# A change to a kernel

A Trainium2 kernel in raw Bass. Each change is traced through the code before it is run; then its result is given, and at the end why.

## The inputs

The reference program's inputs, by name, type and shape:

~~~text
x: float32 [3125, 256]
src: int32 [100000]
dst: int32 [100000]
edge_weight: float32 [100000]
L0_gnn_W: float32 [2, 256, 256]
L0_gnn_attn_l: float32 [2, 256]
L0_gnn_attn_r: float32 [2, 256]
L0_gnn_bias: float32 [2, 256]
L0_ffn_Wg: float32 [256, 8]
L0_ffn_bg: float32 [8]
L0_ffn_W1: float32 [8, 256, 512]
L0_ffn_b1: float32 [8, 512]
L0_ffn_W2: float32 [8, 512, 256]
L0_ffn_b2: float32 [8, 256]
L1_ffn_W_gat: float32 [256, 16]
L1_ffn_att_src: float32 [4, 4]
L1_ffn_att_dst: float32 [4, 4]
L1_ffn_b_gat: float32 [16]
L1_ffn_ln_gamma: float32 [16]
L1_ffn_ln_beta: float32 [16]
L1_ffn_W1: float32 [4, 256, 512]
L1_ffn_b1: float32 [4, 512]
L1_ffn_W2: float32 [4, 512, 256]
L1_ffn_b2: float32 [4, 256]
L1_ffn_edge_index: int32 [2, 65536]
L2_gnn_W_nb: float32 [256, 256]
L2_gnn_b_nb: float32 [256]
L2_gnn_W_self: float32 [256, 256]
L2_gnn_b_self: float32 [256]
L2_ffn_router_w1: float32 [256, 128]
L2_ffn_router_b1: float32 [128]
L2_ffn_router_w2: float32 [128, 6]
L2_ffn_router_b2: float32 [6]
L2_ffn_expert_w1: float32 [6, 256, 256]
L2_ffn_expert_b1: float32 [6, 256]
L2_ffn_expert_w2: float32 [6, 256, 256]
L2_ffn_expert_b2: float32 [6, 256]
L2_ffn_expert_w3: float32 [6, 256, 256]
L2_ffn_expert_b3: float32 [6, 256]
L3_gnn_W: float32 [256, 8, 32]
L3_gnn_att_src: float32 [8, 32]
L3_gnn_att_dst: float32 [8, 32]
L3_gnn_bias: float32 [256]
L3_ffn_router_w: float32 [8, 256]
L3_ffn_w1: float32 [8, 256, 256]
L3_ffn_b1: float32 [8, 256]
L3_ffn_w2: float32 [8, 256, 256]
L3_ffn_b2: float32 [8, 256]
~~~

## The kernel

This version passes the check below. Parts that the changes do not touch are left out, as marked.

~~~python
from contextlib import ExitStack, contextmanager
import concourse.bass as bass
from concourse import mybir
ALU = mybir.AluOpType
ACT = mybir.ActivationFunctionType
F32 = mybir.dt.float32
I32 = mybir.dt.int32
BF16 = mybir.dt.bfloat16
U32 = mybir.dt.uint32
AX = mybir.AxisListType.X
P = 128
D = 256
KT = D // P
LN_EPS = 1e-5
SLOPE = 0.2
U = 5
# ... lines 17 to 21 left out
HALO = 64
# ... lines 23 to 37 left out
    def sb(self, name, shape, dt=F32):
        return self.stack.enter_context(self.nc.sbuf_tensor(f"{self.name}_{name}", shape, dt))
    def sem(self, name):
        s = self.nc.alloc_semaphore(f"{self.name}_{name}")
        self.sems.append(s)
        return s
# ... lines 44 to 54 left out
        sb = lambda n, shape: stack.enter_context(nc.sbuf_tensor(f"{name}_{n}", shape, F32))
# ... lines 56 to 68 left out
        self.eng, self.sem, self.n = eng, sem, 0
# ... lines 70 to 73 left out
    def add(self, ins):
        self.n += 1
        ins.then_inc(self.sem, 1)
    def join(self):
        self.eng.wait_ge(self.sem, self.n)
# ... lines 79 to 81 left out
def when(eng, c, sem, value):
    eng.wait_ge(sem, value)
    eng.sem_inc(c.passed, 1)
# ... lines 85 to 102 left out
        self.keys = nc.dram_tensor(f"{tag}_keys", (1, P * c.NT), F32, kind="Internal").ap()
        self.ranked = nc.dram_tensor(f"{tag}_ranked", (P * c.NT, 4), I32, kind="Internal").ap()
    def allot(self, st, NT):
        sb = lambda n, shape, dt=F32: st.sb(f"{self.tag}_{n}", shape, dt)
        sem = lambda n: st.sem(f"{self.tag}_{n}")
# ... lines 108 to 111 left out
        self.info, self.mine = sb("info", [P, NT, 4], I32), sb("mine", [P, NT, 4], I32)
# ... lines 113 to 120 left out
        self.at, self.at_i = sb("at", [P, NT]), sb("at_i", [P, NT], I32)
# ... lines 122 to 131 left out
        self.asked, self.filled, self.emptied = (sem(n) for n in ("asked", "filled", "emptied"))
# ... lines 133 to 135 left out
def build_graphs(nc, c, m, g, weight, weights_main, wide_row, setting, x):
    NT = c.NT
    HALF = 7
    FLIP = (2, 7)
    F, FG = m.F, g.F
# ... lines 141 to 143 left out
    first, second = (nc.dram_tensor(f"main_{n}", (P * F + HALO, 2), I32, kind="Internal").ap() for n in ("first", "second"))
    ranks = nc.dram_tensor("gate_ranks", (P * NT, 1), I32, kind="Internal").ap()
    with stage(nc, "graphs") as st:
        sb, sem = st.sb, st.sem
# ... lines 148 to 162 left out
        ordered, apart, descents = (sb(n, [P, 1]) for n in ("ordered", "apart", "descents"))
# ... lines 164 to 191 left out
        ps = c.psum
# ... lines 193 to 765 left out
def prepare(nc, c, name, src, weights, width, norm=True, bias=None, attend=None, transposed=False,
            hidden=None, rows=None, own=None, xn_rows=False, scores=None, neighbours=None, keep_xt=False, add=False, ready=None, lead=False, place=None, kept_rows=None, keep_xn=False, row_bias=None, rectify=False, plus=None, xn_to=None, ahead=None, extremes=None):
    NB = c.NT // U
    H = attend[0] if attend else 0
# ... lines 770 to 776 left out
    with stage(nc, name) as st:
        sb, sem = st.sb, st.sem
# ... lines 779 to 781 left out
        xt = sb("xt", [P, 2, U, D]) if not keep_xt else None
        out_rows = sb("rows", [P, c.NT, row_width]) if rows is not None and kept_rows is None else None
# ... lines 784 to 794 left out
        chain_sem, loaded, weighed, flipped_w = (sem(n) for n in ("chain", "loaded", "weighed", "flipped_w"))
        varied, rooted, normed, flipped, turned = (sem(n) for n in ("varied", "rooted", "normed", "flipped", "turned"))
        multiplied, taken, evacuated = (sem(n) for n in ("multiplied", "taken", "evacuated"))
        stored, spread, hidden_in, hidden_out = (sem(n) for n in ("stored", "spread", "hidden_in", "hidden_out"))
        warmed, warm = sb("warmed", [P, 1]), sem("warm")
        ps = c.psum
# ... lines 801 to 1044 left out
def count_neighbours(nc, c, name, table, base_row, counts):
    PAIRS, HI, SUBS = (c.NT + 1) // 2, c.NT, 8
# ... lines 1047 to 1053 left out
    with stage(nc, name) as st:
        sb, sem = st.sb, st.sem
# ... lines 1056 to 1063 left out
        base_f, size = sb("base_f", [1, c.NT + 1]), sb("size", [1, 2 * (PAIRS + 1)])
# ... lines 1065 to 1067 left out
        chain_sem, sized, spread, known = (sem(n) for n in ("chain", "sized", "spread", "known"))
        idx_in, taken, listed, flipped, copied = (sem(n) for n in ("idx_in", "taken", "listed", "flipped", "copied"))
        marked, used, emptied = ([sem(f"{n}_{a}") for a in "ab"] for n in ("marked", "used", "emptied"))
# ... lines 1071 to 1073 left out
        ps = c.psum
# ... lines 1075 to 1095 left out
        with nc.Block() as block:
# ... lines 1097 to 1138 left out
            def _(act):
                def copy(q):
                    when(act, c, flipped, q + 1)
                    act.activation(turned[:, bass.ds((q % 2) * (2 * P), 2 * P)], ps[:, 4, 0:2 * P], ACT.Copy).then_inc(copied, 1)
                def evict(i, s):
# ... lines 1144 to 1146 left out
                    act.activation(out, ps[:, 2 * a:2 * a + 2, 0:J * HI].rearrange("p t (d h) -> p t h d", h=HI), ACT.Copy).then_inc(emptied[a], 1)
# ... lines 1148 to 1158 left out
                with act.Fori(0, trips_n) as e:
                    when(act, c, flipped_x, e + 1)
                    act.activation(turned[:, 0:2 * P], ps[:, 4, 0:2 * P], ACT.Copy).then_inc(copied_x, 1)
            @block.tensor
            def _(pe):
# ... lines 1164 to 1166 left out
                pe.matmul(ps[:, 6, 0:(PAIRS + 1) * 3], c.ones[0:1, :], wide[:, :, :].rearrange("o i k -> o (i k)"), start=True, stop=True).then_inc(spread, 1)
# ... lines 1168 to 1193 left out
                for a in range(2):
                    pe.wait_ge(emptied[a], PAIRS * HALF + 1)
# ... lines 1196 to 1203 left out
            def _(dve):
                ch = Chain(dve, chain_sem)
                for a in range(2):
                    dve.sem_inc(emptied[a], 1)
# ... lines 1208 to 1220 left out
                dve.wait_ge(spread, 1)
# ... lines 1222 to 1275 left out
                with dve.Fori(0, trips_n) as e:
# ... lines 1277 to 1298 left out
                        ch.restart()
                    dve.sem_inc(added_x, 1)
# ... lines 1301 to 1307 stand in the diff
    NG = (c.NT + G - 1) // G
    LAST, COLS = c.NT - (NG - 1) * G, NG * G
# ... lines 1310 to 1312 left out
    assert HI == Q * QH and COLS == c.NT + 1
    with stage(nc, name) as st:
        sb, sem = st.sb, st.sem
# ... lines 1316 to 1322 stand in the diff
        upper, lower, top = (sb(n, [P, 1]) for n in ("upper", "lower", "top"))
        er, z, m, self_w, self_low = (sb(n, [P, COLS]) for n in ("er", "z", "m", "self_w", "self_low"))
        factors = sb("factors", [P, 6, COLS])
        den, ref = sb("den", [P, COLS]), sb("ref", [P, COLS])
        has, now, rden = (sb(n, [P, G]) for n in ("has", "now", "rden"))
        fade, mix = sb("fade", [P, 2, G]), sb("mix", [P, 2, G])
        warmed, warm = sb("warmed", [P, 1]), sem("warm")
# ... lines 1330 to 1338 stand in the diff
        own = own_rows[:, :].rearrange("p (t w) -> p t w", w=RW)
        half = lambda n: bass.ds(n % 2, 1)
        chunk = lambda q: w[:, q * QH:(q + 1) * QH, :].rearrange("p h d -> p (h d)")
# ... lines 1342 to 1349 stand in the diff
        def bands_of(eng):
            eng.wait_ge(known, 1)
            return eng.value_load(bands_i[0:1, 0:1], min_val=1, max_val=1 << 16)
        with nc.Block() as block:
            @block.sync
            def _(sp):
# ... lines 1356 to 1359 left out
                sp.dma_start(all_rows[:, 0:whole, :], rows[0:whole * P, :].rearrange("(t p) w -> p t w", p=P)).then_inc(loaded, 16)
                sp.dma_start(all_rows[0:c.N - whole * P, whole, :], rows[whole * P:c.N, :]).then_inc(loaded, 16)
                for q in range(Q):
                    sp.sem_inc(counts_in[q], 16)
                bands = bands_of(sp)
                with sp.Fori(0, bands) as b:
                    with sp.Fori(0, NG) as g:
                        for q in range(Q):
                            when(sp, c, weighed, (b * NG + g) * Q + (q + 1))
                            when(sp, c, counts_in[q], (b * NG + g) * 16 + 16)
                            sp.dma_start(held_of(b * NG + g, q),
                                         counts[bass.ds(g * P, P), q * (QH * W):(q + 1) * (QH * W)]).then_inc(counts_in[q], 16)
            @block.gpsimd
# ... lines 1373 to 1409 stand in the diff
                    act.activation(fade[:, :, :], fade[:, :, :], ACT.Exp).then_inc(scaled, 1)
                def older(b, g, size):
                    when(act, c, factored, b * NG + g + 1)
                    for k in range(size):
# ... lines 1414 to 1429 stand in the diff
                    for k in range(2):
                        when(act, c, apart, b * 2 + k + 1)
                        part = factors[:, 2:6, :] if k == 0 else factors[:, 0:2, :]
# ... lines 1433 to 1440 stand in the diff
                        group(b, g)
                    group(b, NG - 1, last=True)
                    fades(b, NG - 1)
                    older(b, NG - 1, LAST)
# ... lines 1445 to 1462 stand in the diff
                        when(pe, c, finished, n + 1)
                    when(pe, c, weighed, n * Q + (q + 1) + 2 * Q)
# ... lines 1465 to 1490 stand in the diff
                    group(b, NG - 1, last=True)
            @block.vector
            def _(dve):
                ch = Chain(dve, chain_sem)
                dve.memset(warmed[:, :], 0.0).then_inc(warm, 1)
                ch.add(dve.memset(all_rows[:, whole, :], 0.0))
                ch(dve.memset(all_el[:, whole:whole + 1], 0.0))
                dve.sem_inc(cleared, 1)
                dve.sem_inc(weighed, 2 * Q)
                dve.sem_inc(joined, 2)
# ... lines 1501 to 1529 left out
                if clear:
                    dve.wait_ge(emptied, 1)
                bands = dve.value_load(bands_i[0:1, 0:1], min_val=1, max_val=1 << 16)
                def within(flags, distance):
                    ch(dve.tensor_scalar(flags, distance, upper[:, :], None, ALU.is_le))
                    ch.add(dve.scalar_tensor_tensor(flags, distance, lower[:, :], flags, ALU.is_gt, ALU.mult))
                def arguments(b):
# ... lines 1537 to 1539 left out
                    ch.add(dve.tensor_scalar(factors[:, B, :], z[:, :], KEPT, 0.0, ALU.mult, ALU.min))
                    ch.add(dve.tensor_scalar(factors[:, DD, :], z[:, :], -KEPT, 0.0, ALU.mult, ALU.min))
                    ch(dve.tensor_scalar(factors[:, SA, :], own_far[:, :], upper[:, :], 0.0, ALU.subtract, ALU.min))
                    ch(dve.tensor_scalar(factors[:, SC, :], factors[:, SA, :], SLOPE, None, ALU.mult))
                    dve.sem_inc(apart, 1)
                    within(own_inside[:, :], own_far[:, :])
                    when(dve, c, raised, b * 2 + 1)
                    ch.add(dve.tensor_tensor(self_w[:, :], factors[:, SA, :], factors[:, B, :], ALU.mult))
# ... lines 1548 to 1554 stand in the diff
                    ch(dve.tensor_scalar(factors[:, C, :], factors[:, A, :], SLOPE, None, ALU.mult))
                    dve.sem_inc(apart, 1)
                    within(inside[:, :], far[:, :])
                    when(dve, c, raised, b * 2 + 2)
# ... lines 1559 to 1565 stand in the diff
                        dve.tensor_tensor(chunk(q), chunk(q), low_of(n * Q + q), ALU.max).then_inc(joined, 1)
                        return
# ... lines 1568 to 1574 stand in the diff
                    when(dve, c, joined, n * Q + (q + 3))
                    when(dve, c, counts_in[q], n * 16 + 32)
                    dve.tensor_tensor(chunk(q), chunk(q), held_of(n, q), ALU.mult).then_inc(weighed, 1)
                def compare(b, g, size):
# ... lines 1579 to 1586 stand in the diff
                    ch(dve.tensor_tensor(fade[:, 1, 0:size], m[:, mine], now_, ALU.subtract))
                    ch.add(dve.tensor_scalar(fade[:, :, :], fade[:, :, :], 0.0, None, ALU.min))
                    ch(dve.tensor_copy(ref[:, mine], now_))
                    dve.sem_inc(lowered, 1)
                def factor(b, g, size):
                    n = b * NG + g
# ... lines 1593 to 1625 stand in the diff
                    weigh(b, g, 4)
                with dve.Fori(0, bands) as b:
                    ch.restart()
                    arguments(b)
                    group(b, 0, first=True)
# ... lines 1631 to 1634 left out
                    compare(b, NG - 1, LAST)
                    factor(b, NG - 1, LAST)
                    blend(b, NG - 1, LAST)
# ... lines 1638 to 1641 left out
def attend_features(nc, c, name, counts, base_row, rows, own, neighbours, ends, out):
    HI, G, Q = c.NT, 2, 5
    QH, W = HI // Q, G * P
    NG = (c.NT + G - 1) // G
# ... lines 1646 to 1648 left out
    state = nc.dram_tensor(f"{name}_state", (NG * G * P, ST), F32, kind="Internal").ap()
    with stage(nc, name) as st:
        sb, sem = st.sb, st.sem
# ... lines 1652 to 1657 left out
        diag = dist[:, 0:1, :].rearrange("p o (k n) -> p (o k) n", n=P)
# ... lines 1659 to 1661 left out
        levels, level, turnover, cut = (sb(n, [P, k]) for n, k in (("levels", 1), ("level", 1), ("turnover", 1), ("cut", 2)))
        seen, mine = sb("seen", [P, 2, G, ST]), sb("mine", [P, 2, G, D])
        top, scale, whole_sum, has = sb("top", [P, G, D]), sb("scale", [P, G, D]), sb("sums", [P, G, 2 * D]), sb("has", [P, G, D])
# ... lines 1665 to 1669 left out
        ended, flipped, gapped, gap_flipped, squared, spread = (sem(n) for n in ("ended", "flipped", "gapped", "gap_flipped", "squared", "spread"))
        deep, deepened = sem("deep"), sem("deepened")
        apart, raised, ready, multiplied = (sem(n) for n in ("apart", "raised", "ready", "multiplied"))
        leading, high_part, rest, mid_part, cast, chosen = (sem(n) for n in ("leading", "high_part", "rest", "mid_part", "cast", "chosen"))
        seen_in, lowered, scaled, finished, stored = (sem(n) for n in ("seen_in", "lowered", "scaled", "finished", "stored"))
        ps = c.psum
        def bands_of(eng):
            eng.wait_ge(known, 1)
            return eng.value_load(bands_i[0:1, 0:1], min_val=1, max_val=1 << 16)
# ... lines 1679 to 1685 left out
        with nc.Block() as block:
            @block.sync
            def _(sp):
                def rows_back(q):
                    last = min((q + 1) * QH, whole)
                    for k, target in enumerate((score_rows, feature_rows)):
                        sp.dma_start(target[:, q * QH:last, :],
                                     rows[q * QH * P:last * P, k * D:(k + 1) * D].rearrange("(t p) w -> p t w", p=P)).then_inc(rows_in[q], 16)
# ... lines 1694 to 1701 left out
                bands = bands_of(sp)
                with sp.Fori(0, bands) as b:
                    def loads(b, g, n):
                        for q in range(Q):
                            n = (b * NG + g) * Q + q
                            when(sp, c, cast, n + 1)
                            sp.dma_start(stage_of(n), counts[bass.ds(g * P, P), q * (QH * W):(q + 1) * (QH * W)]).then_inc(counts_in[q], 16)
# ... lines 1709 to 1715 left out
            def _(pool):
                pool.wait_ge(begun, 16)
                pool.sem_inc(finished, 2)
                bands = bands_of(pool)
# ... lines 1720 to 1731 left out
            def _(act):
# ... lines 1733 to 1735 left out
                bands = bands_of(act)
                with act.Fori(0, bands) as b:
                    def parts(q):
                        span = slice(q * QH, (q + 1) * QH)
                        when(act, c, leading, b * Q + (q + 1))
                        act.activation(table[:, 0, span, :], whole_rows[:, :, :], ACT.Copy).then_inc(high_part, 1)
                        when(act, c, rest, b * Q + (q + 1))
                        act.activation(table[:, 1, span, :], whole_rows[:, :, :], ACT.Copy).then_inc(mid_part, 1)
                        if q + 1 < Q:
                            when(act, c, apart, b * Q + (q + 2))
                            act.activation(dist[:, :, :], dist[:, :, :], ACT.Exp).then_inc(raised, 1)
                    def counted(g, q):
                        n = (b * NG + g) * Q + q
                        when(act, c, counts_in[q], (b * NG + g) * 16 + 16)
                        act.activation(stage_of(n), stage_of(n), ACT.Relu, scale=-1.0, bias=cut[:, 0:1]).then_inc(chosen, 1)
                        when(act, c, multiplied, n + 1)
                        when(act, c, chosen, n + 1)
                        act.activation(count[:, q * QH:(q + 1) * QH, :].rearrange("p h d -> p (h d)"), stage_of(n), ACT.Relu,
                                       scale=-1.0, bias=cut[:, 1:2]).then_inc(cast, 1)
                    when(act, c, apart, b * Q + 1)
                    act.activation(dist[:, :, :], dist[:, :, :], ACT.Exp).then_inc(raised, 1)
# ... lines 1757 to 1759 left out
                    def group(b, g, n):
# ... lines 1761 to 1765 left out
                        act.activation(scale[:, 0:n, :], scale[:, 0:n, :], ACT.Exp).then_inc(scaled, 1)
# ... lines 1767 to 1776 left out
            def _(pe):
                pe.sem_inc(multiplied, Q)
                pe.wait_ge(deep, 1)
                pe.matmul(ps[:, 7, 0:1], c.ones[0:1, :], deepest[:, 1:2], start=True, stop=True).then_inc(deepened, 1)
# ... lines 1781 to 1786 left out
                pe.transpose(ps[0:1, 5, 0:P], gap[:, 0:1], c.ident[:, :]).then_inc(gap_flipped, 1)
                pe.wait_ge(squared, 1)
                pe.matmul(ps[:, 6, 0:D], c.ones[:, :], diag[:, :, :].rearrange("p k n -> p (k n)"), start=True, stop=True).then_inc(spread, 1)
                bands = bands_of(pe)
                with pe.Fori(0, bands) as b:
                    def products(b, g, n):
                        for q in range(Q):
# ... lines 1794 to 1804 left out
                            ins.then_inc(multiplied, 1)
                    groups(pe, b, products)
            @block.vector
            def _(dve):
# ... lines 1809 to 1849 left out
                dve.wait_ge(spread, 1)
# ... lines 1851 to 1857 left out
                bands = dve.value_load(bands_i[0:1, 0:1], min_val=1, max_val=1 << 16)
                over = lambda tile, n: tile.unsqueeze(1).broadcast_to([P, n, D])
                with dve.Fori(0, bands) as b:
                    ch.restart()
                    def differences(q):
                        mine = score_rows[:, q * QH:(q + 1) * QH, :]
# ... lines 1864 to 1938 left out
def attend_heads_beside_experts(nc, c, name, table, base_row, rows, H, bias, tiny, router, w_in, b_in, w_out, b_out, out):
    DH = D // H
    VW = H * (DH + 1)
    RW = D + H
    E, HT = w_in.shape[0], w_in.shape[2] // P
    G = 4
    SIZES = (1,) + (G,) * ((c.NT - 1) // G)
# ... lines 1946 to 1948 left out
    with stage(nc, name) as st:
        sb, sem = st.sb, st.sem
# ... lines 1951 to 1962 left out
        xt = sb("xt", [P, G, KT, P])
# ... lines 1964 to 1974 left out
        ps = c.psum
# ... lines 1976 to 1978 left out
        def tiles(eng, tile, step):
# ... lines 1980 to 1993 left out
            last = len(SIZES) - 1
# ... lines 1995 to 2002 left out
        with nc.Block() as block:
# ... lines 2004 to 2150 left out
            def _(dve):
# ... lines 2152 to 2161 left out
                spread = lambda ap, n: ap.unsqueeze(2).broadcast_to([P, H, n])
# ... lines 2163 to 2292 left out
def attend_beside_experts(nc, c, name, table, base_row, step_rows, rows, own_rows, bias, tiny, place, agg, ahead, y):
    H, DH = 4, 4
    VW = H * DH
    RW = VW + 2 * H
    E, HT = ahead.E, ahead.HT
    C = U
# ... lines 2299 to 2304 left out
    by_gate = nc.dram_tensor(f"{name}_by_gate", (c.NT * P, VW), F32, kind="Internal").ap()
    with stage(nc, name) as st:
        sb, sem = st.sb, st.sem
# ... lines 2308 to 2317 left out
        both, part = sb("both", [P, H + VW]), sb("part", [P, VW])
# ... lines 2319 to 2327 left out
        shifted, weighed, closed, kept, placed = (sem(n) for n in ("shifted", "weighed", "closed", "kept", "placed"))
        product, hidden, used, emptied, y_out = (sem(n) for n in ("product", "hidden", "used", "emptied", "y_out"))
        ps = c.psum
        xt = c.xt[:, :].rearrange("p (t k n) -> p t k n", k=KT, n=P)
# ... lines 2332 to 2566 left out
def combine(nc, c, name, y, E):
    C = U
# ... lines 2569 to 2571 left out
        sb, sem = st.sb, st.sem
# ... lines 2573 to 2605 left out
class WeightRows:
    def __init__(self, st, c, setting, t, room=ENTRY):
        sb = st.sb
# ... lines 2609 to 2612 left out
        self.at, self.at_i = sb("set_at", [P, 1]), sb("set_at_i", [P, 1], I32)
# ... lines 2614 to 2617 left out
        self.last = setting.entries.shape[0] - 1
# ... lines 2619 to 2629 left out
    def clear(self, dve, ch):
        c, t, at, at_i = self.c, self.t, self.at, self.at_i
# ... lines 2632 to 2688 left out
def gate(nc, c, name, E, mode, agg=None, gamma=None, beta=None):
    NT = c.NT
    with stage(nc, name) as st:
        sb, sem = st.sb, st.sem
# ... lines 2693 to 2695 left out
        if agg is not None:
            W = 16
# ... lines 2698 to 2703 left out
        with nc.Block() as block:
# ... lines 2705 to 2710 left out
            def _(dve):
                ch = Chain(dve, chain_sem)
                if agg is not None:
                    a3 = agg[:, :].rearrange("p (t w) -> p t w", w=16)
                    sp16 = lambda ap: ap.unsqueeze(2).broadcast_to([P, NT, 16])
                    across = lambda ap: ap.unsqueeze(1).broadcast_to([P, NT, 16])
# ... lines 2717 to 2787 left out
def route_experts(nc, c, name, E, two_softmax, func, layers, routed, done, setting=None):
    inner, (w_last, b_last) = layers[:-1], layers[-1]
    C = 2
    W = C * P
    NT, NL = c.NT, len(inner)
# ... lines 2793 to 2797 left out
    Q, PART, HI = 2 * NT, 10, C * (most + 1)
# ... lines 2799 to 2801 left out
    with stage(nc, name) as st:
        sb, sem = st.sb, st.sem
        s, t1, oh1, oh2, both, rank, cum_a, cum_b = (sb(n, [P, NT, E]) for n in ("s", "t1", "oh1", "oh2", "both", "rank", "cum_a", "cum_b"))
# ... lines 2805 to 2813 left out
        xin, xt, y = sb("xin", [P, C, D]), sb("xt", [P, KT, W]), sb("y", [P, C, D])
# ... lines 2815 to 2824 left out
        marked, scaled, joined, pointed, finished = (sem(n) for n in ("marked", "scaled", "joined", "pointed", "finished"))
# ... lines 2826 to 2832 left out
        ps = c.psum
# ... lines 2834 to 2848 left out
        with nc.Block() as block:
# ... lines 2850 to 2969 left out
            def _(dve):
# ... lines 2971 to 3029 left out
                for k in range(PARTS):
                    mine = slice(k * PART, (k + 1) * PART)
                    if k >= 2:
                        dve.wait_ge(joined, k - 1)
# ... lines 3034 to 3041 left out
                dve.wait_ge(joined, PARTS)
# ... lines 3043 to 3095 left out
                for t in range(NT if two_softmax else 0):
# ... lines 3097 to 3099 left out
                    for weight, rows in ((w1, c.xt), (w2, got)):
                        mine = rows[:, t * D:(t + 1) * D]
                        ch(dve.scalar_tensor_tensor(target, mine, weight[:, t:t + 1], target, ALU.mult, ALU.add))
                ch.join()
def gnn_transformer_kernel(nc, a, out):
    c = Core()
    c.N = a["x"].shape[0]
    c.NT = -(-c.N // P)
    NT = c.NT
    rows_of = lambda w: nc.dram_tensor(f"rows_{w}_{nc.next_id()}", (c.N, w), F32, kind="Internal").ap()
    own_of = lambda w: nc.dram_tensor(f"own_{w}_{nc.next_id()}", (NT * P, w), F32, kind="Internal").ap()
# ... lines 3111 to 3114 left out
    with ExitStack() as ctx:
        def sb(name, shape, dt=F32):
            return ctx.enter_context(nc.sbuf_tensor(name, shape, dt))
        c.x = sb("x", [P, NT * D])
        c.xt = sb("xt", [P, NT * D])
# ... lines 3120 to 3123 left out
        c.ident, c.before, c.ones = sb("ident", [P, P]), sb("before", [P, P]), sb("ones", [P, P])
# ... lines 3125 to 3127 left out
        c.psum = ctx.enter_context(nc.psum_tensor("ps", [P, 8, 512], F32))
# ... lines 3129 to 3133 left out
        c.first = sb("first", [P, 2, 2])
        wide_row = sb("wide_row", [1, 1], I32)
        table_main = nc.dram_tensor("table_main", (blocks_of(E_main, in_main) * P * in_main[0], 1), I32, kind="Internal").ap()
        counts = nc.dram_tensor("counts", (-(-NT // 2) * P, NT * 2 * P), F32, kind="Internal").ap()
# ... lines 3138 to 3143 left out
        entries_of = lambda name, F: nc.dram_tensor(name, (P * F // SLOTS, ENTRY), I32, kind="Internal").ap()
        entries_main, weights_main, entries_gate = (entries_of(*v) for v in (("entries_main", F_main), ("weights_main", F_main), ("entries_gate", F_gate)))
        with stage(nc, "begin") as st:
            counted, filled = (st.sem(n) for n in ("counted", "filled"))
            ids_i = st.sb("ids_i", [P, NT], I32)
            with nc.Block() as block:
# ... lines 3150 to 3156 left out
                def _(pool):
                    pool.iota(iota_i[:, :], pattern=[[1, D]], base=0, channel_multiplier=0).then_inc(counted, 1)
                    pool.iota(ids_i[:, :], pattern=[[P, NT]], base=0, channel_multiplier=1).then_inc(counted, 1)
                    pool.memset(c.ident[:, :], 0.0).then_inc(filled, 1)
                    pool.memset(c.before[:, :], 1.0).then_inc(filled, 1)
                    pool.wait_ge(filled, 2)
                    pool.affine_select(out=c.ident[:, :], in_=c.ident[:, :], compare_op=ALU.not_equal, fill=1.0,
                                       base=0, pattern=[[-1, P]], channel_multiplier=1)
                    pool.affine_select(out=c.before[:, :], in_=c.before[:, :], compare_op=ALU.is_gt, fill=0.0,
                                       base=0, pattern=[[1, P]], channel_multiplier=-1)
        setting.entries, setting.weights = entries_main, weights_main
        gate_src, gate_dst = a["L1_ffn_edge_index"][0, :], a["L1_ffn_edge_index"][1, :]
        main_graph = Graph(nc, c, "main", a["dst"], a["src"], E_main, F_main, 14, NT, table_main, base_main, entries_main, in_main)
        gate_graph = Graph(nc, c, "gate", gate_dst, gate_src, E_gate, F_gate, 16, 2 * NT, table_gate, base_gate, entries_gate, in_gate, steps_gate)
# ... lines 3171 to 3183 stand in the diff
        y = nc.dram_tensor("l1_y", (4, NT * P, D), F32, kind="Internal").ap()
        rows, own = rows_of(16 + 8), own_of(16 + 8)
        flat = lambda v: v.rearrange("h d -> (h d)")
# ... lines 3187 to 3195 left out
        rows, own = rows_of(2 * D), own_of(2 * D)
        with nc.sbuf_tensor("l2_ends", [P, 2, D], F32) as ends:
            prepare(nc, c, "l2p", c.x, (a["L2_gnn_W_self"], a["L2_gnn_W_nb"]), 2 * D, transposed=True,
                    bias=[(0, a["L2_gnn_b_self"]), (D, a["L2_gnn_b_nb"])], rows=rows, own=own, xn_rows=True, neighbours=c.xt, extremes=ends)
# ... lines 3200 to 3205 left out
        rows = rows_of(D + 8)
# ... lines 3207 to 3226 left out
~~~

## The check

Each version is built for the chip and then run in the instruction-level simulator with its race detector on. The run must end, and the outputs must be finite and agree with the reference within bounds. A version can fail by a data race, a semaphore race, a deadlock, NaN or inf, wrong values, a read of memory that it has not written, or a refusal by the build. The simulator fills memory that was never written with NaN and refuses most reads of bytes that still belong to an earlier tile. The race detector takes semaphore waits and drains, with what follows from them, as order. Queue order serves between TensorE's matmuls and transposes, except in the row-tile case below; on another engine it does not order a compute instruction's write after an earlier compute instruction's read, whatever the distance. It also counts as data races, when nothing orders them, two engines on one PSUM bank and 32-partition quadrant, reads included; two matmuls from different row tiles of one tiling mode into one bank and quadrant; and two Pool instructions in which different Q7 cores both read or both write the same 16 partitions, the cores being counted from each operand's start partition. A wait on an engine's compute instruction covers its earlier compute instructions. Most reads of SBUF or PSUM bytes last written under another tensor's name are refused, padding included.

## Change 1, to the kernel above

~~~diff
--- before.py
+++ after.py
@@ -1301,7 +1301,7 @@
                     when(dve, c, settled, e + 2)
                     ch(dve.tensor_copy(where_i[:, :], where[:, :]))
                     dve.sem_inc(told, 1)
-def attend_dense(nc, c, name, counts, rows, own_rows, out, clear):
+def attend_dense(nc, c, name, counts, rows, own_rows, out, clear, per_tile):
     RW = D + 2
     HI, G, Q = c.NT, 2, 5
     QH, W = HI // Q, G * P
@@ -1316,7 +1316,10 @@
         all_rows, all_el = sb("all_rows", [P, HI, RW]), sb("all_el", [P, HI])
         held = sb("held", [P, 2, HI, W])
         w, low = sb("w", [P, HI, W]), sb("low", [P, 2, QH * W])
-        diag, self_d = sb("diag", [P, 2 * G, P]), sb("self_d", [P, G, P])
+        diag = sb("diag", [P, 2 * G, P])
+        tall, across = sb("tall", [2 * COLS, P]), sb("across", [P, 2, 2, W])
+        rows_turned, rows_out, rows_kept, across_in = (sem(n) for n in ("rows_turned", "rows_out", "rows_kept", "across_in"))
+        own_mix, all_den = sb("own_mix", [P, G]), sb("all_den", [P, G])
         far, own_far, inside, own_inside, under = (sb(n, [P, COLS]) for n in ("far", "own_far", "inside", "own_inside", "under"))
         ends, ends_t, ends_d, spans = sb("ends", [P, 2]), sb("ends_t", [2, 1]), sb("ends_d", [2, 2]), sb("spans", [P, 3])
         gap, bands_i = sb("gap", [1, 1]), sb("bands_i", [1, 1], I32)
@@ -1330,9 +1333,9 @@
         chain_sem, cleared, loaded, known = (sem(n) for n in ("chain", "cleared", "loaded", "known"))
         counts_in = [sem(f"counts_in_{q}") for q in range(Q)]
         ended, ended_t, ended_d, el_in = sem("ended"), sem("ended_t"), sem("ended_d"), sem("el_in")
-        apart, raised, selfed, cut, emptied = (sem(n) for n in ("apart", "raised", "selfed", "cut", "emptied"))
-        diagonal, spread, selves, lifted, joined = (sem(n) for n in ("diagonal", "spread", "selves", "lifted", "joined"))
-        weighed, multiplied, summed = (sem(n) for n in ("weighed", "multiplied", "summed"))
+        apart, raised, cut, emptied = (sem(n) for n in ("apart", "raised", "cut", "emptied"))
+        diagonal, spread, lifted, joined = (sem(n) for n in ("diagonal", "spread", "lifted", "joined"))
+        weighed, multiplied = (sem(n) for n in ("weighed", "multiplied"))
         lowered, scaled, factored, faded, finished = (sem(n) for n in ("lowered", "scaled", "factored", "faded", "finished"))
         ps = c.psum
         A, C, B, DD, SA, SC = range(6)
@@ -1342,8 +1345,9 @@
         low_of = lambda n: low[:, half(n), :].rearrange("p o n -> p (o n)")
         low_at = lambda n, h: low[:, half(n), h * W:(h + 1) * W].rearrange("p o n -> p (o n)")
         held_of = lambda n, q: held[:, half(n), q * QH:(q + 1) * QH, :].rearrange("p o h d -> p (o h d)")
-        spread_of = lambda n, a, b: ps[:, bass.ds(4 + n % 2, 1), a:b].rearrange("p o n -> p (o n)")
-        spread_too = lambda n: ps[:, bass.ds(6 + n % 2, 1), 0:W].rearrange("p o n -> p (o n)")
+        spread_now = ps[:, 4, :]
+        spread_of = lambda n, which, first: (spread_now[:, which * W:(which + 1) * W] if first else
+                                             across[:, bass.ds(n % 2, 1), which, :].rearrange("p o n -> p (o n)"))
         sums_of = lambda n, k, size: ps[:, bass.ds((n % 2) * G + k, 1), 0:size].rearrange("p o n -> p (o n)")
         dens_of = lambda n, size: ps[:, bass.ds((n % 2) * G, size), D:D + 1].rearrange("p k n -> p (k n)")
         out_of = lambda g, k: out[:, bass.ds((g * G + k) * D, D)]
@@ -1373,37 +1377,46 @@
             def _(pool):
                 if clear:
                     pool.memset(out[:, :], 0.0).then_inc(emptied, 1)
+                bands = bands_of(pool)
+                with pool.Fori(0, bands) as b:
+                    when(pool, c, rows_kept, b * 16 + 16)
+                    with pool.Fori(1, NG) as g:
+                        n = b * NG + g
+                        when(pool, c, weighed, n * Q + Q)
+                        pool.dma_start(across[:, bass.ds(n % 2, 1), :, :].rearrange("p o k w -> p (o k) w"),
+                                       bass.AP(per_tile.tensor, g * W, [[0, P], [COLS * P, 2], [1, W]])).then_inc(across_in, 16)
             @block.scalar
             def _(act):
                 act.wait_ge(warm, 1)
                 act.activation(warmed[:, :], warmed[:, :], ACT.Exp)
                 bands = bands_of(act)
-                def diagonals(b, g):
+                def diagonals(b):
+                    for k in range(G):
+                        act.activation(diag[:, k, :], c.ident[:, :], ACT.Copy, scale=factors[:, B, k:k + 1])
+                    for k in range(G):
+                        ins = act.activation(diag[:, G + k, :], c.ident[:, :], ACT.Copy, scale=factors[:, DD, k:k + 1])
+                    ins.then_inc(diagonal, 1)
+                def keep_rows(b):
+                    when(act, c, rows_turned, b + 1)
+                    when(act, c, rows_kept, b * 16)
+                    act.activation(tall[:, :], ps[0:2 * COLS, 5, 0:P], ACT.Copy).then_inc(rows_out, 1)
+                    when(act, c, rows_out, b + 1)
+                    act.dma_start(per_tile.rearrange("(r p) -> r p", p=P), tall[:, :]).then_inc(rows_kept, 16)
+                def lift(b, g, q, first):
                     n = b * NG + g
-                    when(act, c, spread, n + 1)
-                    for k in range(G):
-                        act.activation(diag[:, k, :], c.ident[:, :], ACT.Copy, scale=factors[:, B, bass.ds(g * G + k, 1)])
-                    for k in range(G):
-                        ins = act.activation(diag[:, G + k, :], c.ident[:, :], ACT.Copy, scale=factors[:, DD, bass.ds(g * G + k, 1)])
-                    ins.then_inc(diagonal, 1)
-                def own_diagonals(b, g, size):
-                    when(act, c, summed, b * NG + g + 1)
-                    for k in range(size):
-                        ins = act.activation(self_d[:, k, :], c.ident[:, :], ACT.Copy, scale=self_w[:, bass.ds(g * G + k, 1)])
-                    ins.then_inc(selves, 1)
-                def lift(b, g, q):
-                    n = b * NG + g
-                    if q == 0:
-                        when(act, c, spread, n + 2)
+                    if q == 0 and first:
+                        when(act, c, spread, b + 1)
+                    if q == 0 and not first:
+                        when(act, c, across_in, (b * (NG - 1) + g) * 16)
                     when(act, c, joined, n * Q + (q + 1))
                     for h in range(QH):
                         at = q * QH + h
-                        ins = act.activation(low_at(n * Q + q, h), spread_of(n, W, 2 * W), ACT.Copy, scale=factors[:, C, at:at + 1])
+                        ins = act.activation(low_at(n * Q + q, h), spread_of(n, 1, first), ACT.Copy, scale=factors[:, C, at:at + 1])
                     if q not in BY_VECTOR:
                         when(act, c, multiplied, n * Q + (q + 1))
                         for h in range(QH):
                             at = q * QH + h
-                            ins = act.activation(w[:, at, :], spread_of(n, 0, W), ACT.Copy, scale=factors[:, A, at:at + 1])
+                            ins = act.activation(w[:, at, :], spread_of(n, 0, first), ACT.Copy, scale=factors[:, A, at:at + 1])
                     ins.then_inc(lifted, 1)
                 def fades(b, g):
                     when(act, c, lowered, b * NG + g + 1)
@@ -1414,16 +1427,13 @@
                         ins = act.activation(out_of(g, k), out_of(g, k), ACT.Copy, scale=mix[:, 0, k:k + 1])
                     ins.then_inc(faded, 1)
                 def group(b, g, first=False, last=False):
-                    lift(b, g, 0)
-                    lift(b, g, 1)
-                    lift(b, g, 2)
-                    if not last:
-                        diagonals(b, g + 1)
-                    lift(b, g, 3)
+                    lift(b, g, 0, first)
+                    lift(b, g, 1, first)
+                    lift(b, g, 2, first)
+                    lift(b, g, 3, first)
                     if not first:
                         fades(b, g - 1)
-                    lift(b, g, 4)
-                    own_diagonals(b, g, LAST if last else G)
+                    lift(b, g, 4, first)
                     if not first:
                         older(b, g - 1, G)
                 with act.Fori(0, bands) as b:
@@ -1433,8 +1443,8 @@
                         act.activation(part, part, ACT.Exp).then_inc(raised, 1)
                         if k == 0:
                             when(act, c, raised, b * 2 + 1)
-                            diagonals(b, 0)
-                    when(act, c, selfed, b + 1)
+                            diagonals(b)
+                            keep_rows(b)
                     when(act, c, cut, b + 1)
                     group(b, 0, first=True)
                     with act.Fori(1, NG - 1) as g:
@@ -1445,18 +1455,16 @@
             @block.tensor
             def _(pe):
                 pe.sem_inc(multiplied, Q)
-                pe.sem_inc(spread, 1)
-                pe.sem_inc(summed, 1)
                 pe.wait_ge(ended, 1)
                 pe.transpose(ps[0:2, 7, 0:P], ends[:, :], c.ident[:, :]).then_inc(ended_t, 1)
                 pe.wait_ge(ended_d, 1)
                 pe.matmul(ps[:, 7, P:P + 2], c.ones[0:2, :], ends_d[:, :], start=True, stop=True).then_inc(ended_t, 1)
                 bands = bands_of(pe)
-                def spreads(b, g):
-                    n = b * NG + g
-                    when(pe, c, diagonal, n + 1)
-                    pe.matmul(spread_of(n, 0, 2 * W), c.ones[:, :], diag[:, :, :].rearrange("p k n -> p (k n)"), start=True, stop=True)
-                    pe.matmul(spread_too(n), c.ones[:, :], diag[:, 0:G, :].rearrange("p k n -> p (k n)"), start=True, stop=True).then_inc(spread, 1)
+                def spreads(b):
+                    when(pe, c, raised, b * 2 + 1)
+                    pe.transpose(ps[0:2 * COLS, 5, 0:P], factors[:, B:DD + 1, :].rearrange("p k t -> p (k t)"), c.ident[:, :]).then_inc(rows_turned, 1)
+                    when(pe, c, diagonal, b + 1)
+                    pe.matmul(spread_now, c.ones[:, :], diag[:, :, :].rearrange("p k n -> p (k n)"), start=True, stop=True).then_inc(spread, 1)
                 def products(b, g, q, size):
                     n = b * NG + g
                     if q == 0:
@@ -1465,26 +1473,17 @@
                     for k in range(size):
                         for h in range(QH):
                             at = q * QH + h
-                            ins = pe.matmul(sums_of(n, k, D + 1), w[:, at, k * P:(k + 1) * P], all_rows[:, at, 1:RW], start=(at == 0), stop=False)
+                            ins = pe.matmul(sums_of(n, k, D + 1), w[:, at, k * P:(k + 1) * P], all_rows[:, at, 1:RW], start=(at == 0), stop=(at == HI - 1))
                     ins.then_inc(multiplied, 1)
-                def own_products(b, g, size):
-                    n = b * NG + g
-                    when(pe, c, selves, n + 1)
-                    for k in range(size):
-                        ins = pe.matmul(sums_of(n, k, D + 1), self_d[:, k, :], own_rows[:, bass.ds((g * G + k) * RW + 1, D + 1)], start=False, stop=True)
-                    ins.then_inc(summed, 1)
                 def group(b, g, last=False):
                     size = LAST if last else G
                     products(b, g, 0, size)
                     products(b, g, 1, size)
-                    if not last:
-                        spreads(b, g + 1)
                     products(b, g, 2, size)
                     products(b, g, 3, size)
                     products(b, g, 4, size)
-                    own_products(b, g, size)
                 with pe.Fori(0, bands) as b:
-                    spreads(b, 0)
+                    spreads(b)
                     pe.wait_ge(loaded, 32)
                     with pe.Fori(0, NG - 1) as g:
                         group(b, g)
@@ -1548,7 +1547,6 @@
                     ch(dve.tensor_tensor(self_low[:, :], factors[:, SC, :], factors[:, DD, :], ALU.mult))
                     ch(dve.tensor_tensor(self_w[:, :], self_w[:, :], self_low[:, :], ALU.max))
                     ch(dve.tensor_tensor(self_w[:, :], self_w[:, :], own_inside[:, :], ALU.mult))
-                    dve.sem_inc(selfed, 1)
                     dve.wait_ge(el_in, 32)
                     ch(dve.tensor_scalar(far[:, 0:HI], all_el[:, :], spans[:, 0:1], None, ALU.subtract))
                     ch(dve.tensor_scalar(factors[:, A, :], far[:, :], upper[:, :], 0.0, ALU.subtract, ALU.min))
@@ -1559,7 +1557,7 @@
                     ch.join()
                     ch(dve.tensor_tensor(factors[:, A:C + 1, :], factors[:, A:C + 1, :], inside[:, :].unsqueeze(1).broadcast_to([P, 2, COLS]), ALU.mult))
                     dve.sem_inc(cut, 1)
-                def join(b, g, q):
+                def join(b, g, q, first):
                     n = b * NG + g
                     when(dve, c, lifted, n * Q + (q + 1))
                     if q not in BY_VECTOR:
@@ -1568,7 +1566,7 @@
                     when(dve, c, multiplied, n * Q + (q + 1))
                     for h in range(QH):
                         at = q * QH + h
-                        ins = dve.scalar_tensor_tensor(w[:, at, :], spread_too(n), factors[:, A, at:at + 1], low_at(n * Q + q, h), ALU.mult, ALU.max)
+                        ins = dve.scalar_tensor_tensor(w[:, at, :], spread_of(n, 0, first), factors[:, A, at:at + 1], low_at(n * Q + q, h), ALU.mult, ALU.max)
                     ins.then_inc(joined, 1)
                 def weigh(b, g, q):
                     n = b * NG + g
@@ -1579,8 +1577,9 @@
                     n = b * NG + g
                     mine = bass.ds(g * G, size)
                     has_, now_ = has[:, 0:size], now[:, 0:size]
-                    when(dve, c, summed, n + 2)
-                    ch(dve.tensor_scalar(has_, dens_of(n, size), 0.0, 0.5, ALU.is_gt, ALU.subtract))
+                    when(dve, c, multiplied, n * Q + 2 * Q)
+                    ch(dve.tensor_tensor(all_den[:, 0:size], dens_of(n, size), self_w[:, mine], ALU.add))
+                    ch(dve.tensor_scalar(has_, all_den[:, 0:size], 0.0, 0.5, ALU.is_gt, ALU.subtract))
                     ch(dve.scalar_tensor_tensor(now_, has_, -2.0 * START, m[:, mine], ALU.mult, ALU.min))
                     ch(dve.tensor_tensor(now_, now_, ref[:, mine], ALU.max))
                     ch.add(dve.tensor_tensor(fade[:, 0, 0:size], ref[:, mine], now_, ALU.subtract))
@@ -1593,33 +1592,38 @@
                     mine = bass.ds(g * G, size)
                     when(dve, c, scaled, n + 1)
                     ch.add(dve.tensor_tensor(mix[:, 0, 0:size], den[:, mine], fade[:, 0, 0:size], ALU.mult))
-                    ch(dve.tensor_tensor(mix[:, 1, 0:size], dens_of(n, size), fade[:, 1, 0:size], ALU.mult))
+                    ch(dve.tensor_tensor(mix[:, 1, 0:size], all_den[:, 0:size], fade[:, 1, 0:size], ALU.mult))
                     ch(dve.tensor_tensor(den[:, mine], mix[:, 0, 0:size], mix[:, 1, 0:size], ALU.add))
                     ch(dve.tensor_scalar(rden[:, 0:size], den[:, mine], 1e-37, None, ALU.max))
                     ch(dve.reciprocal(rden[:, 0:size], rden[:, 0:size]))
                     ch.add(dve.tensor_tensor(mix[:, 0, 0:size], mix[:, 0, 0:size], rden[:, 0:size], ALU.mult))
                     ch(dve.tensor_tensor(mix[:, 1, 0:size], fade[:, 1, 0:size], rden[:, 0:size], ALU.mult))
                     dve.sem_inc(factored, 1)
+                    ch.add(dve.tensor_tensor(own_mix[:, 0:size], self_w[:, mine], mix[:, 1, 0:size], ALU.mult))
                 def blend(b, g, size):
                     when(dve, c, faded, b * NG + g + 1)
                     for k in range(size):
                         ch.add(dve.scalar_tensor_tensor(out_of(g, k), sums_of(b * NG + g, k, D), mix[:, 1, k:k + 1], out_of(g, k), ALU.mult, ALU.add))
                     ch.join()
+                    for k in range(size):
+                        mine = own_rows[:, bass.ds((g * G + k) * RW + 1, D)]
+                        ch.add(dve.scalar_tensor_tensor(out_of(g, k), mine, own_mix[:, k:k + 1], out_of(g, k), ALU.mult, ALU.add))
+                    ch.join()
                     dve.sem_inc(finished, 1)
                 def group(b, g, first=False):
                     ch.restart()
-                    join(b, g, 0)
-                    join(b, g, 1)
+                    join(b, g, 0, first)
+                    join(b, g, 1, first)
                     weigh(b, g, 0)
-                    join(b, g, 2)
+                    join(b, g, 2, first)
                     weigh(b, g, 1)
                     if not first:
                         compare(b, g - 1, G)
-                    join(b, g, 3)
+                    join(b, g, 3, first)
                     weigh(b, g, 2)
                     if not first:
                         factor(b, g - 1, G)
-                    join(b, g, 4)
+                    join(b, g, 4, first)
                     weigh(b, g, 3)
                     if not first:
                         blend(b, g - 1, G)
@@ -3171,13 +3175,14 @@
         build_graphs(nc, c, main_graph, gate_graph, a["edge_weight"].bitcast(I32), weights_main, wide_row, setting, a["x"])
         by_block = lambda w: w.rearrange("(k p) n -> p k n", p=P)
         count_neighbours(nc, c, "count", table_main, base_main, counts)
+        per_tile = nc.dram_tensor("l0_per_tile", (2 * (NT + 1) * P,), F32, kind="Internal").ap()
         for l in range(2):
             rows = rows_of(D + 2)
             with nc.sbuf_tensor(f"own_rows_{l}", [P, NT * (D + 2)], F32) as own_rows:
                 prepare(nc, c, f"l0p{l}", c.xt if l else c.x, by_block(a["L0_gnn_W"][l]), D, norm=(l == 0), rectify=(l == 1),
                         attend=(1, a["L0_gnn_attn_l"][l], a["L0_gnn_attn_r"][l]), rows=rows, lead=True, kept_rows=own_rows,
                         row_bias=a["L0_gnn_bias"][l])
-                attend_dense(nc, c, f"l0a{l}", counts, rows, own_rows, c.xt, l == 0)
+                attend_dense(nc, c, f"l0a{l}", counts, rows, own_rows, c.xt, l == 0, per_tile)
         prepare(nc, c, "l0f", c.x, by_block(a["L0_ffn_Wg"]), 8, plus=c.xt, bias=[(0, a["L0_ffn_bg"])], scores=c.lg, keep_xn=True, xn_to=routed)
         route_experts(nc, c, "l0e", 8, False, ACT.Gelu, [(a["L0_ffn_W1"], a["L0_ffn_b1"]), (a["L0_ffn_W2"], a["L0_ffn_b2"])], routed, done,
                       setting=setting)
~~~

### Trace

1. The hunks in order.
- Signature: `attend_dense` takes `per_tile`.
- Buffers: `self_d` (1024 B per partition) goes. `tall` [2*COLS, 128], `across` [P, 2, 2, W], `own_mix`, `all_den` and semaphores `rows_turned`, `rows_out`, `rows_kept`, `across_in` come.
- Semaphores `selfed`, `selves`, `summed` go.
- `spread_of` and `spread_too` (banks 4 and 5, 6 and 7 by parity) become one `spread_now` in bank 4 for the first group, and `across` in SBUF for the others.
- Pool: a loop of broadcast loads from `per_tile` into `across`.
- ACT: `diagonals` once per band; `keep_rows` copies bank 5 to `tall` and stores it; `lift` takes `first`; `own_diagonals` goes.
- PE: `spreads` once per band, with a transpose into bank 5; `own_products` goes.
- DVE: `join` reads `spread_of(n, 0, first)`; `compare` forms `all_den`; `factor` forms `own_mix`; `blend` adds own rows.
- Caller: a DRAM tensor of 2*(NT+1)*128 floats.

2. Shapes of the row path. `COLS == c.NT + 1`, G = 2, so NG = COLS/2, W = 256 and LAST = 1. The transpose takes `factors[:, B:DD+1, :]`, [128, 2*COLS], into `ps[0:2*COLS, 5, 0:P]`. Row k*COLS + t of `tall` lands at (k*COLS + t)*128. The Pool load starts at g*256, with steps COLS*128 over two and 1 over 256. For g = NG-1 the last index is COLS*128 + (NG-1)*256 + 255 = 2*COLS*128 - 1, the last element. Row 0 is B and row 1 is DD, as in the diagonals. Indices close.

3. Are `tall` and `per_tile` ordered? PE waits `raised` b*2+1, transposes, increments `rows_turned`. ACT waits b+1, copies, waits `rows_out` b+1, then stores. Pool waits `rows_kept` b*16+16. In band b+1 the rewrite of `per_tile` follows ACT's own wait for `across_in` (b*(NG-1) + NG-1)*16, which is every read of band b. The next write of bank 5 waits on a later `raised`, an ACT increment behind the copy. Closed.

4. Is an `across` slot overwritten early? Pool waits `weighed` n*Q+Q. DVE preloads 2*Q, so this asks for (n-1)*Q weighs: groups 0 to n-2 complete. Slot n%2 was last used by group n-2, and its joins precede its weighs, with ACT's lifts before the joins through `lifted`. Closed. For n = 1 the wait is 10, met by the preload; for n = 2 it is 15, after group 0.

5. Does `across_in` keep its increments apart? Load n+1 is issued once group n-1 is weighed. Load n was issued after group n-2. Neither Pool nor anything in group n-1 waits for load n; only `lift(n, 0)` does. So load 2 may be issued while load 1 is in flight, both raising one semaphore, while ACT waits for 16. The Trainium skill's DMA page warns that two DMAs in flight on one semaphore can let a wait pass before the first has landed. The sync queue's loop guards against that with `when(sp, c, counts_in[q], (b * NG + g) * 16 + 16)`; the Pool loop has no such line. This is a possible semaphore race, from g = 1 on.

6. Which engines read bank 4 in the first group? ACT in `lift`: `spread_of(n, 1, first)`, columns 256 to 511, for every q. DVE in `join`, for q in BY_VECTOR: `dve.scalar_tensor_tensor(w[:, at, :], spread_of(n, 0, first), ...)`, columns 0 to 255. Both cover all 128 partitions of the same bank. The removed `spread_too` gave DVE a copy in bank 6 or 7, away from ACT's bank 4 or 5.

7. Does a semaphore keep them apart? Take n = 0 with q in BY_VECTOR. ACT runs `lift(q)`, which increments `lifted` to q+1, then goes to `lift(q+1)`. That waits `joined` >= q+2. `dve.sem_inc(joined, 2)` preloads 2, so only q joins, 0 to q-1, are needed; join(q) is not among them. With q = 0 the wait is for 2 and passes at once. DVE's join(q) waits `lifted` q+1, and `multiplied` q+1, which PE's preload of Q = 5 meets. So `lift(q+1)` reading bank 4 and `join(q)` reading bank 4 have no order. The `low` buffer has two halves precisely so that they overlap.

8. Can membership of BY_VECTOR avoid it? Its definition is left out. Only q = 4 alone would escape: lift(4) precedes join(4), and the next lift, of g = 1, reads SBUF. Under that value, though, the old parity of banks 4 and 5 would already have separated join(4) from the next group's lift, and the second matmul into `spread_too` would have had no use. The printed code therefore points to a q below 4. The Trainium skill's PSUM page lists a ScalarE read with a VectorE read on one bank and quadrant as a collision, disjoint columns included, and the check counts reads.

9. Arithmetic of the self term. After group n `multiplied` is Q + (n+1)*Q = n*Q + 2*Q, which `compare` awaits. `all_den` adds `self_w` to the PSUM denominator, one PSUM input. `own_mix` is chained before `blend`, whose first `ch.join()` separates the two updates of `out_of`. Own rows are sliced from column 1, as in the old product, and D wide. Removed semaphores have no waiters left in the printed lines. Closed.

10. PE and operands. The spread matmul is 512 columns, one bank. `stop=(at == HI - 1)` closes each chain. A rewrite of bank 4 in band b+1 follows `raised` of that band, after DVE finished band b. Memory grows by about 3.6 KiB in this stage; the total cannot be formed from the printed lines.

11. Weighing. The shared read of bank 4 by ACT and DVE in group 0 comes first in the run and recurs in each band; the `across_in` overlap comes later, with g = 1 and 2. The forecast is a PSUM bank conflict, reported as a data race; the remaining doubt is the unprinted BY_VECTOR.

Verdict before the run: it fails with a data race (chance of passing: 8 in 100).

### Result

The version failed with a data race.

~~~text
PsumBankConflict: PSUM bank conflict (core 0): DVE READ(ps) and the earlier Activation READ(ps) both use PSUM bank 4, partitions 0-31, and nothing orders them: the earlier instruction is Activation instruction #304 and engine DVE is only synchronized with Activation instructions through #302.
Prior Instruction I-5863 : ACT Activation out=[dt.float32@l0a0_low_set:R[Activation_tmp_5861][[2560, 128], [1, 256]]] in=[dt.float32@ps_set+2304:[[4096, 128], [1, 256]], 0, dt.float32@l0a0_factors_set+37:[[156, 128], [1, 1]], 0] func=ActivationFunctionType.Copy 
Current Instruction I-6881 : DVE TensorScalarPtr out=[dt.float32@l0a0_w_set+1280:[[6400, 128], [1, 256]]] in=[dt.float32@ps_set+2048:[[4096, 128], [1, 256]], dt.float32@l0a0_factors_set+5:[[156, 128], [1, 1]], dt.float32@l0a0_low_set:R[DVE_tmp_6888][[2560, 128], [1, 256]]] op0=AluOpType.mult reverse0=False op1=AluOpType.max reverse1=False apply_transpose=False is_tensor_scalar_addr=False is_scalar_tensor_tensor=True is_tensor_tensor_scan=False negate_second_output=False 
~~~

## Trying a fix

Steps 6 and 7 found it: the message's Activation read, `ps_set+2304`, is `lift`; its DVE read, `ps_set+2048`, is `join` into `w` at 1280, q = 1. DVE is synchronized only through #302, not #304. Step 5's `across_in` overlap is mended too.

~~~diff
--- before.py
+++ after.py
@@ -1346,5 +1346,5 @@
         low_at = lambda n, h: low[:, half(n), h * W:(h + 1) * W].rearrange("p o n -> p (o n)")
         held_of = lambda n, q: held[:, half(n), q * QH:(q + 1) * QH, :].rearrange("p o h d -> p (o h d)")
-        spread_now = ps[:, 4, :]
+        spread_now, spread_too = ps[:, 4, :], ps[:, 6, 0:W]
         spread_of = lambda n, which, first: (spread_now[:, which * W:(which + 1) * W] if first else
                                              across[:, bass.ds(n % 2, 1), which, :].rearrange("p o n -> p (o n)"))
@@ -1384,4 +1384,5 @@
                         n = b * NG + g
                         when(pool, c, weighed, n * Q + Q)
+                        when(pool, c, across_in, (b * (NG - 1) + (g - 1)) * 16)
                         pool.dma_start(across[:, bass.ds(n % 2, 1), :, :].rearrange("p o k w -> p (o k) w"),
                                        bass.AP(per_tile.tensor, g * W, [[0, P], [COLS * P, 2], [1, W]])).then_inc(across_in, 16)
@@ -1465,5 +1466,6 @@
                     pe.transpose(ps[0:2 * COLS, 5, 0:P], factors[:, B:DD + 1, :].rearrange("p k t -> p (k t)"), c.ident[:, :]).then_inc(rows_turned, 1)
                     when(pe, c, diagonal, b + 1)
-                    pe.matmul(spread_now, c.ones[:, :], diag[:, :, :].rearrange("p k n -> p (k n)"), start=True, stop=True).then_inc(spread, 1)
+                    pe.matmul(spread_now, c.ones[:, :], diag[:, :, :].rearrange("p k n -> p (k n)"), start=True, stop=True)
+                    pe.matmul(spread_too, c.ones[:, :], diag[:, 0:G, :].rearrange("p k n -> p (k n)"), start=True, stop=True).then_inc(spread, 1)
                 def products(b, g, q, size):
                     n = b * NG + g
@@ -1567,5 +1569,5 @@
                     for h in range(QH):
                         at = q * QH + h
-                        ins = dve.scalar_tensor_tensor(w[:, at, :], spread_of(n, 0, first), factors[:, A, at:at + 1], low_at(n * Q + q, h), ALU.mult, ALU.max)
+                        ins = dve.scalar_tensor_tensor(w[:, at, :], spread_too if first else spread_of(n, 0, first), factors[:, A, at:at + 1], low_at(n * Q + q, h), ALU.mult, ALU.max)
                     ins.then_inc(joined, 1)
                 def weigh(b, g, q):
~~~

In the first group ACT reads only bank 4 and DVE's `join` only bank 6, which no other printed line of the stage now uses. `spread` rises on the second matmul, so one wait covers both banks. Pool waits for each `across` load before issuing the next, and the first such wait is for 0, so no cycle forms. No space is added. Remaining risks are the space total, left-out lines and faults in the row path that the early stop hid. Chance of passing: 80 in 100.

The patched version passed the check.

The run confirms that separate banks for ACT and DVE remove the reported conflict; it was not run on a chip. The patch cures the fault for one more matmul per band and use of bank 6. The added `across_in` wait gives up having two `across` loads in flight. No run tested that line alone, so no run shows the semaphore race that it guards against or that the line is needed.

## Why change 1 failed

The deciding rule, in the message and the Trainium skill's PSUM page, is that two engines on one bank and quadrant collide, reads included. Before the change `spread_too` protected these lines: it gave DVE its own copy in bank 6 or 7. A chip would be harmed if the reads overlap: that page measures error 1004 and wrong data.

The trace in hindsight. Step 7 decided it, by finding that lift(q+1) needs only q joins. Three steps are false in a detail. Step 4 says that slot n%2 "was last used by group n-2"; at g = 2 group n-2 is the band's group 0, which reads PSUM and no `across` slot, though the wait still covers the slot's earlier uses. Step 10 says "about 3.6 KiB", but the printed shapes add 4624 bytes per partition and drop 1024, which is 3600 bytes, or about 3.5 KiB. Step 8 says "Only q = 4 alone would escape", but an empty BY_VECTOR would escape too, since DVE would then read no spread in `join`. Step 8 also rested on a left-out definition; the message settles it, because join(1) takes the vector path, so 1 is in BY_VECTOR.

Step 5's second fault, two `across` loads on one semaphore, was not shown by a run, because the failing run stopped before it. The patched version lacks the overlap: before load g of band b, Pool waits for `across_in` to reach `(b * (NG - 1) + (g - 1)) * 16`, the full count of every earlier load. The new increments are then ordered after the ones that ACT's wait for the previous load counted.

To carry over. When a change merges per-engine PSUM copies of one value into a single bank, check that semaphores order every pair of reads by ScalarE and VectorE in that bank and quadrant, disjoint columns included. A preloaded handshake that lets one engine run ahead does not order them.
